# A change to a kernel

A Trainium2 kernel in raw Bass. Each change is traced through the code before it is run; then its result is given, and at the end why.

## The inputs

From the reference program:

~~~python
kernel_name = 'mk_prb_d2_jaxref_r8_2f1d19'
~~~

The reference program's inputs, by name, type and shape:

~~~text
L0_attn_x: float32 [8, 512, 128]
L0_attn_Wq: float32 [128, 128]
L0_attn_bq: float32 [128]
L0_attn_Wk: float32 [2, 128, 128]
L0_attn_bk: float32 [2, 128]
L0_attn_Wv: float32 [2, 128, 128]
L0_attn_bv: float32 [2, 128]
L0_attn_Wo: float32 [128, 128]
L0_attn_bo: float32 [128]
L0_attn_ln_g: float32 [128]
L0_attn_ln_b: float32 [128]
L0_ffn_router_w: float32 [8, 128]
L0_ffn_router_b: float32 [8]
L0_ffn_expert_w: float32 [8, 128, 128]
L0_ffn_expert_b: float32 [8, 128]
L1_attn_wq: float32 [128, 128]
L1_attn_wk: float32 [128, 128]
L1_attn_wv: float32 [128, 128]
L1_attn_wgq: float32 [128, 64]
L1_attn_wgk: float32 [128, 64]
L1_attn_wgv: float32 [128, 64]
L1_attn_r_out_w: float32 [64, 128]
L1_attn_gate_local_w: float32 [16, 8]
L1_attn_gate_remote_w: float32 [16, 8]
L1_attn_w_out: float32 [128, 128]
L1_ffn_gate_w: float32 [8, 128]
L1_ffn_w1: float32 [8, 128, 512]
L1_ffn_b1: float32 [8, 512]
L1_ffn_w2: float32 [8, 512, 128]
L1_ffn_b2: float32 [8, 128]
~~~

## The kernel

This version passes the check below. Parts that the changes do not touch are left out, as marked.

~~~python
from contextlib import ExitStack
import concourse.bass as bass
from concourse import mybir
F32 = mybir.dt.float32
BF16 = mybir.dt.bfloat16
I32 = mybir.dt.int32
ALU = mybir.AluOpType
ACT = mybir.ActivationFunctionType
AX = mybir.AxisListType.X
P = 128
EPS = 1e-5
NEG = -1e30
BAD_ROW = 1 << 20
class Chain:
    def __init__(self, eng, sem):
        self.eng, self.sem, self.n = eng, sem, 0
    def after(self, ins):
        ins.then_inc(self.sem, 1)
        self.n += 1
    def sync(self):
        self.eng.wait_ge(self.sem, self.n)
    def link(self, ins):
        self.after(ins)
        self.sync()
    def restart(self):
        self.sync()
        self.eng.sem_clear(self.sem)
        self.n = 0
def build(nc, d, out, sorted0, sorted1, ydram):
    B, S, C = d["L0_attn_x"].shape
    E = d["L0_ffn_router_w"].shape[0]
# ... lines 32 to 34 left out
    H, LH, HD, W, NL = 16, 8, 8, 32, 64
    T = S // P
    NT = B * T
    FC = F // P
# ... lines 39 to 41 left out
    NB = S // W
# ... lines 43 to 46 left out
    x_v = d["L0_attn_x"].rearrange("b (t p) c -> p (b t) c", p=P)
# ... lines 48 to 50 left out
    with ctx:
        def sb(name, shape, dt=F32):
            return ctx.enter_context(nc.sbuf_tensor(name, shape, dt))
        def sem(name):
            return ctx.enter_context(nc.semaphore(name))
        x_all = sb("x_all", [P, NT, C])
# ... lines 57 to 83 left out
        rwT = sb("rwT", [C, 2, E])
# ... lines 85 to 87 left out
        rb_bc = sb("rb_bc", [P, E])
# ... lines 89 to 91 left out
        bparts = sb("bparts", [1, 3, 3 * C], BF16)
# ... lines 93 to 104 left out
        lg = sb("lg", [P, NT, E])
# ... lines 106 to 115 left out
        gate = sb("gate", [P, 2, NT])
# ... lines 117 to 127 left out
        st_all = sb("st_all", [P, NT, 6])
        mean = sb("mean", [P, NT])
        nq = sb("nq", [P, NT])
        st4 = sb("st4", [P, T, 6])
        mv4 = sb("mv4", [P, T, 2])
        rstd = sb("rstd", [P, NT])
# ... lines 134 to 144 left out
        psum = ctx.enter_context(nc.psum_tensor("psum", [P, 8, 512], F32))
        s_x = sem("s_x")
# ... lines 147 to 153 left out
        s_chain = sem("s_chain")
        s_achain = sem("s_achain")
        s_tr = sem("s_tr")
        s_trc = sem("s_trc")
        s_split = sem("s_split")
        s_phase = sem("s_phase")
# ... lines 160 to 165 stand in the diff
        s_root = sem("s_root")
        s_rt = sem("s_rt")
        s_rex = sem("s_rex")
        s_rps = sem("s_rps")
        s_slot = sem("s_slot")
        s_sc = sem("s_sc")
# ... lines 172 to 174 left out
        def alone(eng):
            eng.sem_inc(s_alone, 1)
# ... lines 177 to 182 left out
        raw_r = view(2 * C, parts=E).rearrange("p (n c) -> p n c", n=2)
        raw_b = view(P, parts=E * FC)
        brow = view(3 * C, parts=1)
        bres = view(3 * C, parts=1)
        N_W = 15
        def load_list(eng, sem_, pairs):
# ... lines 189 to 196 stand in the diff
                (raw[:, 3:5, :], d["L0_attn_Wv"].rearrange("k o c -> o k c")),
                (raw[:, 5, :], d["L0_attn_Wo"]),
                (raw_r[:, 0, :], d["L0_ffn_router_w"]),
                (raw_r[:, 1, :], d["L1_ffn_gate_w"]),
                (raw_e, d["L0_ffn_expert_w"].rearrange("e o c -> o e c")),
                (raw_b, d["L1_ffn_b1"].rearrange("e (j f) -> (e j) f", f=P)),
                (lng[:, :], d["L0_attn_ln_g"].rearrange("(c o) -> c o", o=1)),
                (lnb[:, :], d["L0_attn_ln_b"].rearrange("(c o) -> c o", o=1)),
                (bo_row[:, :], d["L0_attn_bo"].rearrange("(o c) -> o c", o=1)),
                (brow[:, 0:C], d["L0_attn_bq"].rearrange("(o c) -> o c", o=1)),
# ... lines 207 to 212 stand in the diff
                v = dst.rearrange("(n p) c -> p n c", p=P)
                sp.dma_start(v, pre_row.unsqueeze(1).to_broadcast([P, dst.shape[0] // P, ROW])).then_inc(sem_, 16)
            load_list(sp, s_w2, [
                (glr[:, 0, :], d["L1_attn_gate_local_w"].rearrange("h e -> (h e)").partition_broadcast(P)),
                (glr[:, 1, :], d["L1_attn_gate_remote_w"].rearrange("h e -> (h e)").partition_broadcast(P)),
                (wq1[:, :], d["L1_attn_wq"]),
# ... lines 219 to 232 left out
        def setup_pool(g):
            ch = Chain(g, s_pool)
# ... lines 235 to 255 left out
            def keep(view, pattern, base, mult, fill=0.0, op=ALU.is_ge):
                ch.link(g.affine_select(out=view, in_=view, compare_op=op, fill=fill, base=base, pattern=pattern,
                                        channel_multiplier=mult))
# ... lines 259 to 283 left out
        def setup_pe(pe):
# ... lines 285 to 296 left out
            mm.then_inc(s_tr, 1)
            pe.wait_ge(s_trc, 1)
            pe.matmul(psum[:, 4, 0:C], lnb[:, 0:1].to_broadcast([C, P]), woT[:, :], start=True, stop=False)
            pe.wait_ge(s_split, 1)
            pe.matmul(psum[:, 4, 0:C], ones_row, bo_row[:, :], start=False, stop=True).then_inc(s_tr, 1)
        def setup_dve(v):
# ... lines 303 to 313 stand in the diff
                                     psum[:, 0, C:3 * C].rearrange("p (k c) -> p k c", k=NK),
                                     ident[:, :].unsqueeze(1).to_broadcast([P, NK, C]), ALU.add))
            ch.after(v.tensor_tensor(wvT[:, 0, :], psum[:, 0, 3 * C:4 * C], ident[:, :], ALU.add))
            ch.after(v.tensor_tensor(wvT[:, 1, :], psum[:, 1, 0:C], ident[:, :], ALU.add))
            ch.after(v.tensor_copy(rwT[:, :, :].rearrange("p a e -> p (a e)"), psum[:, 1, 2 * C:2 * C + 2 * E]))
            ch.after(v.tensor_scalar(wog[:, :], psum[:, 1, C:2 * C], lng[:, 0:1], None, ALU.mult))
# ... lines 320 to 327 left out
            ch.restart()
        def layer1_dve(v):
            ch = Chain(v, s_chain)
# ... lines 331 to 333 left out
            ch.after(v.tensor_scalar(head_m[:, :], head_m[:, :], SCORE, None, ALU.mult))
            ch.after(v.tensor_scalar(gk_m[:, :], block1[0:64, :], SCORE, None, ALU.mult))
            ch.after(v.tensor_scalar(wgk[:, :], wgk[:, :], NL / S, None, ALU.mult))
            ch.after(v.tensor_scalar(wgv[:, :], wgv[:, :], NL / S, None, ALU.mult))
            ch.after(v.tensor_scalar(wout[:, :], wout[:, :], 0.5, None, ALU.mult))
            ch.link(v.tensor_tensor(glr[:, :, :], glr[:, :, :], wq1[:, :].unsqueeze(1).to_broadcast([C, 2, C]),
                                    ALU.mult))
            ch.link(v.tensor_reduce(wg16[:, :, :], glr[:, :, :].rearrange("p a (h e) -> p a h e", e=HD), AX,
                                    ALU.add))
            ch.after(v.tensor_copy(wgate[:, :, :, :], wg16[:, :, :].unsqueeze(3).to_broadcast([C, 2, H, HD])))
            ch.restart()
        def batch(bt):
            return bt[0] + bt[1] * 2
        def two_deep(eng, stage):
            stage(eng, None, (0, 0))
            with eng.Fori(0, B // 2 - 1) as i:
                stage(eng, (0, i), (1, i))
# ... lines 351 to 428 stand in the diff
                    r = cur[0] % 2
                    k = batch(cur) + B * layer
                    pe.wait_ge(s_xn, k + 1)
                    pe.wait_ge(s_xT2, k + 1)
                    for t in range(T):
                        mm = pe.transpose(psum[:, r, t * P:(t + 1) * P], xns[r][:, t, :], ident[:, :])
# ... lines 435 to 453 stand in the diff
                    act.wait_ge(s_tp, k + 3)
                    act.wait_ge(s_lg, k + 1)
                    act.activation(xns_T[r], psum[:, r, :], ACT.Copy).then_inc(s_xT, 1)
                    act.activation(xnT_all[:, bass.ds(b * S, S)], psum[:, r, :], ACT.Copy).then_inc(s_xT2, 1)
        def bc_e(a):
            return a.unsqueeze(2).to_broadcast([P, NT, E])
# ... lines 460 to 467 stand in the diff
            v.engine_nop().then_inc(s_rt, 1)
            def first_of(dst, src, peak):
                ch.link(v.tensor_tensor(rc[:, :, :], src, bc_e(peak), ALU.is_equal))
                ch.link(v.tensor_tensor(rc[:, :, :], rc[:, :, :],
                                        desc[:, :].unsqueeze(1).to_broadcast([P, NT, E]), ALU.mult))
                ch.link(v.tensor_reduce(tie[:, :], rc[:, :, :], AX, ALU.max))
                ch.link(v.tensor_tensor(dst, rc[:, :, :], bc_e(tie[:, :]), ALU.is_equal))
            first_of(m1[:, :, :], lg[:, :, :], top[:, :])
            mask = m1
            if layer:
                ch.link(v.tensor_scalar(rd[:, :, :], m1[:, :, :], NEG, None, ALU.mult))
                ch.link(v.tensor_tensor(rd[:, :, :], rd[:, :, :], lg[:, :, :], ALU.add))
# ... lines 480 to 485 left out
            v.wait_ge(s_rex, layer + 1)
            ch.link(v.tensor_reduce(den[:, :], ex[:, :, :], AX, ALU.add))
            ch.link(v.reciprocal(gate[:, 0, :], den[:, :]))
            if layer:
                ch.link(v.tensor_tensor(rc[:, :, :], ex[:, :, :], m2[:, :, :], ALU.mult))
                ch.link(v.tensor_reduce(tie[:, :], rc[:, :, :], AX, ALU.add))
                ch.link(v.tensor_tensor(gate[:, 1, :], tie[:, :], gate[:, 0, :], ALU.mult))
            v.wait_ge(s_rps, layer + 1)
# ... lines 494 to 496 left out
            src, dst = ra, rc
            step = 1
            while step < NT:
                ch.after(v.tensor_copy(dst[:, 0:step, :], src[:, 0:step, :]))
                ch.link(v.tensor_tensor(dst[:, step:NT, :], src[:, step:NT, :], src[:, 0:NT - step, :], ALU.add))
                src, dst = dst, src
                step *= 2
            ch.link(v.tensor_copy(cnt[:, :], src[:, NT - 1, :]))
            ch.link(v.tensor_tensor(rd[:, :, :], src[:, :, :], tot, ALU.subtract))
# ... lines 506 to 508 left out
            ch.link(v.tensor_tensor(c3, cnt[:, :].unsqueeze(2).to_broadcast([P, E, NT]),
                                    big_t[:, :].unsqueeze(1).to_broadcast([P, E, NT]), ALU.is_gt))
# ... lines 511 to 519 left out
            ch.link(v.tensor_tensor(dst2[:, :], src2[:, :], cnt[:, :], ALU.subtract))
            ch.link(v.tensor_scalar(dst2[:, :], dst2[:, :], float(P), None, ALU.mult))
            ch.link(v.tensor_tensor(rd[:, :, :], rd[:, :, :], dst2[:, :].unsqueeze(1).to_broadcast([P, NT, E]),
                                    ALU.add))
            for c, m in ((0, m1), (1, m2))[:layer + 1]:
                ch.link(v.tensor_tensor(rc[:, :, :], rd[:, :, :], m[:, :, :], ALU.mult))
# ... lines 526 to 528 left out
            ch.link(v.tensor_tensor(c4, kidx[:, 0:nt].unsqueeze(2).to_broadcast([P, nt, E]),
                                    src2[:, :].unsqueeze(1).to_broadcast([P, nt, E]), ALU.is_ge))
            ch.link(v.tensor_reduce(kexp[:, 0:nt], c4, AX, ALU.add))
            ch.link(v.tensor_scalar(expert[:, layer, 0:nt], kexp[:, 0:nt], float(E - 1), None, ALU.min))
            ch.restart()
            v.engine_nop().then_inc(s_slot, 1)
        def routing_act(act, layer):
            act.wait_ge(s_rt, 3 * layer + 1)
            act.activation(ex[:, :, :], ra[:, :, :], ACT.Exp).then_inc(s_rex, 1)
        def routing_pe(pe, layer):
            pe.wait_ge(s_rt, 3 * layer + 2)
# ... lines 540 to 542 left out
        def scatter_pool(g, layer, choice, dst):
            g.wait_ge(s_slot, layer + 1)
            g.wait_ge(s_cp, B * (layer + 1) + 2)
            g.wait_ge(s_pre[layer], 16)
            for t in range(NT):
                g.indirect_dma_start(out=dst, out_offset=bass.IndirectOffsetOnAxis(ap=slot[:, choice, t:t + 1], axis=0),
# ... lines 549 to 585 left out
        (a_q, a_tqr, a_uqr, a_zqr, a_sqr, a_nsq, a_nsu, a_k, a_tkr, a_ukr, a_k2r, a_red, a_root, b_all) = (
            sem(n) for n in ("a_q a_tqr a_uqr a_zqr a_sqr a_nsq a_nsu a_k a_tkr a_ukr a_k2r a_red a_root "
# ... lines 588 to 621 left out
        def expert0(eng, grp, j):
            return eng.value_load(expert[0:1, 0, bass.ds(batch(grp) * 4 + j, 1)], min_val=0, max_val=E - 1)
        def group_pe_transposes(pe, grp):
            r = grp[0] % 2
            pe.wait_ge(g_ld[r], (uses(grp) + 1) * 16)
            alone(pe)
# ... lines 628 to 630 left out
        def group_pe_products(pe, grp):
            experts = [expert0(pe, grp, j) for j in range(4)]
            pe.wait_ge(g_xTr, batch(grp) + 1)
            alone(pe)
            pe.wait_ge(g_yr, batch(grp) + 1)
            alone(pe)
            for j in range(4):
                e = experts[j]
                pe.matmul(psum[:, 3, j * C:(j + 1) * C], g_xT[:, j * P:(j + 1) * P],
                          weT[:, bass.ds(e, 1), :].rearrange("p a f -> p (a f)"), start=True, stop=False)
                mm = pe.matmul(psum[:, 3, j * C:(j + 1) * C], ones_row,
                               eb_row[:, bass.ds(e, 1), :].rearrange("p a f -> p (a f)"), start=False, stop=True)
# ... lines 643 to 652 left out
        def group_pool(g, grp):
            r = grp[0] % 2
            g.wait_ge(g_yr, batch(grp) + 2)
            alone(g)
            for j in range(4):
                g.indirect_dma_start(out=ydram, out_offset=bass.IndirectOffsetOnAxis(
                    ap=g_x[r][:, j, C + 1:C + 2].bitcast(I32), axis=0), in_=g_y[r][:, j, :], in_offset=None,
                    bounds_check=ydram.shape[0] - 1, oob_is_err=False).then_inc(g_sc[r], 16)
        def feat_pe(pe, prev, cur):
            if cur:
                b, r = batch(cur), cur[0] % 2
                pe.wait_ge(a_ld[r], (cur[1] + (cur[0] // 2 + 1)) * 16)
                pe.wait_ge(a_uqr, b + 1)
                pe.matmul(psum[:, r, :], b3[:, 0:C], onesb[0:3, :], start=True, stop=False)
                pe.matmul(psum[:, r, :], wqT[:, :], a_xT[r], start=False, stop=True).then_inc(a_q, 1)
                pe.wait_ge(a_ukr, b + 1)
# ... lines 669 to 683 left out
        def feat_act(act, prev, cur):
            if cur:
                b, r = batch(cur), cur[0] % 2
                act.wait_ge(a_q, b + 1)
                act.wait_ge(a_zqr, b + 1)
                act.activation(a_uq[r], psum[:, r, :], ACT.Tanh, scale=0.5).then_inc(a_tqr, 1)
                act.wait_ge(a_k, b + 1)
                act.wait_ge(a_ukr, b + 1)
                act.activation(a_tk[r], keys_psum(r), ACT.Tanh, scale=0.5).then_inc(a_tkr, 1)
            if prev:
                b = batch(prev)
                act.wait_ge(a_ukr, b + 3)
                act.wait_ge(a_red, b + 1)
                act.activation(a_k2, a_uk[:, bass.ds(b * 2 * S, 2 * S)], ACT.Square, bias=1.0).then_inc(a_k2r, 1)
            if cur:
                b, r = batch(cur), cur[0] % 2
                act.wait_ge(a_uqr, b + 3)
                act.wait_ge(a_nsq, b)
                act.activation(a_sq[r], a_uq[r], ACT.Square, bias=1.0).then_inc(a_sqr, 1)
        def feat_dve(v, prev, cur):
            if cur:
                b, r = batch(cur), cur[0] % 2
                v.wait_ge(a_tqr, b + 1)
                v.scalar_tensor_tensor(out=a_uq[r], in0=a_uq[r], scalar=1.0, in1=psum[:, r, :], op0=ALU.add,
                                       op1=ALU.mult).then_inc(a_uqr, 1)
                v.wait_ge(a_uqr, b + 3)
                v.tensor_scalar(a_zqs[:, bass.ds(b * S, S)], a_uq[r], 1.0, None, ALU.add).then_inc(a_zqr, 1)
                v.wait_ge(a_tkr, b + 1)
                v.scalar_tensor_tensor(out=a_uk[:, bass.ds(b * 2 * S, 2 * S)], in0=a_tk[r], scalar=1.0,
                                       in1=keys_psum(r), op0=ALU.add, op1=ALU.mult).then_inc(a_ukr, 1)
            if prev:
                b, r = batch(prev), prev[0] % 2
                v.wait_ge(a_k2r, b + 1)
                v.tensor_reduce(a_nn[:, bass.ds(b * NN, NKN)], a_k2.rearrange("p (n e) -> p n e", e=HD), AX,
                                ALU.add).then_inc(a_red, 1)
                v.wait_ge(a_nsq, b + 2)
                v.tensor_copy(a_nn[:, bass.ds(b * NN + NKN, NQN)], psum[:, 6 + r, 0:NQN]).then_inc(a_nsu, 1)
        def roots_act(act):
            act.wait_ge(a_red, 1 + B)
            act.wait_ge(a_nsu, 2 + B)
            act.activation(a_nn, a_nn, ACT.Sqrt).then_inc(a_root, 1)
        def roots_dve(v):
# ... lines 726 to 728 left out
            v.wait_ge(a_zqr, 2 + B)
            v.wait_ge(a_sqr, B)
            v.sem_inc(b_all, 1)
        def state_pe(pe, three, two, one, grp):
# ... lines 733 to 750 left out
            if two:
                b, r = batch(two), two[0] % 2
                pe.wait_ge(b_bd, b + 1)
                alone(pe)
# ... lines 755 to 767 left out
            if one:
                b, r = batch(one), one[0] % 2
                pe.wait_ge(b_kh, b + 1)
                for k in range(NK):
                    for t in range(T):
                        mm = pe.matmul(psum[:, 0, k * NG:(k + 1) * NG], a_kh[r][:, t, k, :],
                                       xr_all[:, bass.ds(b * T + t, 1), 0:NG].rearrange("p a c -> p (a c)"),
# ... lines 775 to 777 left out
        def state_act(act, three, two, one, grp):
# ... lines 779 to 783 left out
            if three:
                b, r = batch(three), three[0] % 2
                act.wait_ge(b_rl, b + 1)
                for t in range(T):
                    ins = act.activation(a_on[:, t, :], a_o[r][:, t, :], ACT.Identity, bias=a_nb[:, t:t + 1],
                                         scale=a_rl[:, t:t + 1])
                ins.then_inc(b_on, 1)
# ... lines 791 to 803 left out
            if two:
                b = batch(two)
                act.wait_ge(b_ve, b + 1)
                act.activation(a_ve[:, :], a_ve[:, :], ACT.Sqrt).then_inc(b_sq, 1)
            group_results(act, grp)
        def state_dve(v, three, two, one, grp):
            ch = Chain(v, s_chain)
            if three:
                v.wait_ge(b_sq, batch(three) + 1)
                ch.link(v.reciprocal(a_rl[:, :], a_ve[:, :]))
                v.scalar_tensor_tensor(out=a_nb[:, :], in0=mv4[:, :, 0], scalar=-1.0, in1=a_rl[:, :], op0=ALU.mult,
                                       op1=ALU.mult).then_inc(b_rl, 1)
                v.wait_ge(b_rl, batch(three) + 1)
            if one:
                b, r = batch(one), one[0] % 2
                ch.after(v.reciprocal(a_kn[:, :], a_nn[:, bass.ds(b * NN, NKN)]))
                ch.after(v.reciprocal(a_rq[r][:, :], a_nn[:, bass.ds(b * NN + NKN, NQN)]))
            if two:
                b, r = batch(two), two[0] % 2
                v.wait_ge(b_st, b + 1)
                for k in range(NK):
                    ch.after(v.scalar_tensor_tensor(out=a_s[:, k, :], in0=bv_bc[:, k, :],
                                                    scalar=a_G[r][:, k, C:C + 1],
                                                    in1=psum[:, 2, 2 * C + k * C:2 * C + (k + 1) * C],
                                                    op0=ALU.mult, op1=ALU.add))
                ch.sync()
                ch.link(v.tensor_tensor(a_s[:, 0, :], a_s[:, 0, :], a_s[:, 1, :], ALU.mult))
                v.tensor_tensor(a_bd, a_s[:, 0, :], bmask[:, :, :].rearrange("p h e -> p (h e)"),
                                ALU.mult).then_inc(b_bd, 1)
                v.wait_ge(b_bd, b + 1)
            alone(v)
            ch.sync()
            if one:
                b, r = batch(one), one[0] % 2
                v.scalar_tensor_tensor(out=a_kh[r].rearrange("p t k (h e) -> p (t k h) e", e=HD),
                                       in0=a_uk[:, bass.ds(b * 2 * S, 2 * S)].rearrange("p (n e) -> p n e", e=HD),
                                       scalar=1.0, in1=a_kn[:, :].unsqueeze(2).to_broadcast([P, NKN, HD]),
                                       op0=ALU.add, op1=ALU.mult).then_inc(b_kh, 1)
                v.wait_ge(b_kh, b + 1)
            if two:
                b, r = batch(two), two[0] % 2
                v.wait_ge(b_out, b + 1)
                ch.link(v.tensor_tensor(a_o[r].rearrange("p t (h e) -> p (t h) e", e=HD),
                                        psum[:, 4, :].rearrange("p (h e) -> p h e", e=HD),
                                        a_rq[r][:, :].unsqueeze(2).to_broadcast([P, T * H, HD]), ALU.mult))
                for t in range(T):
                    ch.after(v.bn_stats(st4[:, t, :], a_o[r][:, t, :]))
# ... lines 851 to 854 left out
                v.tensor_scalar(a_ve[:, :], mv4[:, :, 1], EPS, None, ALU.add).then_inc(b_ve, 1)
            alone(v)
            ch.restart()
        def state_pool(g, three, two, one, grp):
            if three:
                b = batch(three)
                g.wait_ge(b_w, b + 2)
                alone(g)
                xb = x_all[:, bass.ds(b * T, T), :]
                g.tensor_tensor(xb, xb, a_w.rearrange("p (t c) -> p t c", t=T), ALU.add).then_inc(b_xu, 1)
            group_pool(g, grp)
        def states(eng, stage):
            stage(eng, None, None, (0, 0), (0, 0))
            stage(eng, None, (0, 0), (1, 0), (1, 0))
            with eng.Fori(0, B // 2 - 1) as i:
# ... lines 870 to 873 left out
        def bias_pool(g):
            g.wait_ge(s_bo, 1)
            g.wait_ge(s_phase, 6)
            with g.Fori(0, B) as b:
                xb = x_all[:, bass.ds(b * T, T), :]
                g.tensor_tensor(xb, xb, bo_bc[:, :].unsqueeze(1).to_broadcast([P, T, C]), ALU.add).then_inc(s_bo, 1)
# ... lines 880 to 890 left out
        def steps(eng, lead, lag, step):
            for k in range(-lead, RING):
                step(k, 0, k)
            with eng.Fori(1, NT1 // RING - 1) as i:
# ... lines 895 to 905 left out
        def ffn_sp(sp):
            sv = sorted1.rearrange("(n p) c -> p n c", p=P)
            def step(k, i, r):
                t = tile(k, i, r, -1)
                if t:
# ... lines 911 to 915 left out
                    sp.dma_start(f_w1[rr % 4], w1[:, bass.ds(e, 1), :].rearrange("p a f -> p (a f)")).then_inc(
                        f_w[rr % 4], 16)
                t = tile(k, i, r, 0)
                if t:
# ... lines 920 to 925 left out
                    sp.dma_start(f_x[rr], sv[:, bass.ds(n, 1), :].rearrange("p a c -> p (a c)")).then_inc(
# ... lines 927 to 957 left out
        def ffn_act(act):
            def step(k, i, r):
# ... lines 960 to 965 left out
                if t:
# ... lines 967 to 969 left out
                    for j in range(FC):
                        ins = act.activation(f_hT[rr % 4][:, j * P:(j + 1) * P],
                                             psum[:, 2 + rr % 2, j * P:(j + 1) * P], ACT.Relu,
                                             bias=b1T[:, bass.ds(e * FC + j, 1)])
                    ins.then_inc(f_hTr, 1)
# ... lines 975 to 999 left out
        def y0_loads(sp):
            for r in range(2):
                sp.wait_ge(g_sc[r], 64 * (NGR // 2))
            for b in range(B):
                if b >= 2:
                    sp.wait_ge(s_yu, b - 1)
                sp.dma_start(yl[b % 2], y_v[:, 0, b * T:(b + 1) * T, :]).then_inc(s_yl[b % 2], 16)
        start_views()
        W2 = 2 * W
        XP = W + S
# ... lines 1010 to 1074 left out
        def attn1_init(g):
            ch = Chain(g, s_pool)
# ... lines 1077 to 1099 left out
        def attn1_pe(pe, prev, cur, nxt):
# ... lines 1101 to 1131 left out
            def scores(u):
                o, rdy = begin(acc(f"S{u}", cur))
                if u < 8:
                    if u == 0:
                        pe.wait_ge(c_qr, batch(cur) + 1)
                    pe.matmul(o, selq[:, :, :].rearrange("p h q -> p (h q)"),
                              lmask[:, 0 if u == 0 else 1, :, :].rearrange("p k j -> p (k j)").unsqueeze(1)
                              .to_broadcast([P, G, 2 * W2]), start=True, stop=False, skip_group_check=True)
# ... lines 1140 to 1145 left out
                else:
# ... lines 1147 to 1150 left out
                    pe.matmul(o, selr[:, :], gmask[:, t, :].unsqueeze(1).to_broadcast([P, LH, NL]), start=True,
# ... lines 1152 to 1188 left out
            def tail(name):
                if not prev:
                    return
                if name == "remT":
                    pe.wait_ge(c_remr, batch(prev) + 1)
                    o, rdy = begin(pt_bank("remT", prev))
                    alone(pe)
# ... lines 1196 to 1228 left out
        def attn1_act(act, prev, cur, nxt):
# ... lines 1230 to 1233 left out
            def queries(heads):
                o, free = bank(acc("Q", nxt))
                for h in heads:
                    ins = act.activation(c_q[:, :, h, :], o.rearrange("p (n q) -> p n q", n=NB), ACT.Copy,
                                         scale=head_m[:, h:h + 1])
                if G - 1 in heads:
                    ins.then_inc(free, 1)
            def keys(groups):
                o, free = bank(acc("K", nxt))
                for g in groups:
                    ins = act.activation(c_kz[:, g, W:XP], o, ACT.Copy, scale=row_m[:, g:g + 1])
                if G - 1 in groups:
                    ins.then_inc(free, 1)
                    act.wait_ge(free, acc("K", nxt)[3] + 1)
                    act.sem_inc(c_qr, 1)
            def gates(name, dst):
                o, free = bank(acc(name, cur))
                act.activation(dst, o, ACT.Tanh, scale=0.5).then_inc(free, 1)
                if name == "gr":
                    act.wait_ge(free, acc("gr", cur)[3] + 1)
                    act.sem_inc(c_tr_, 1)
            def window_values(hf, bt):
                o, free = bank(acc(f"V{hf}", bt))
                ov = o.rearrange("p (j g e) -> p j g e", j=4, g=G)
                for bb in range(2):
                    row = slice(64 * bb, 64 * bb + 64)
                    ins = act.activation(c_v[row, 4 * hf:4 * hf + 4, :, bb, 0:W], ov[row, :, :, :], ACT.Copy)
                ins.then_inc(free, 1)
                act.wait_ge(free, acc(f"V{hf}", bt)[3] + 1)
                act.sem_inc(c_vr[hf], 1)
            def latent_queries():
# ... lines 1265 to 1267 left out
                act.sem_inc(c_gqr, 1)
            def latent_values():
                o, free = bank(acc("GV", cur))
                ov = o[:, 0:LAT].rearrange("p (j b e) -> p j b e", j=LH // 2, b=2)
                for bb in range(2):
                    row = slice(64 * bb, 64 * bb + 64)
                    ins = act.activation(c_gv[row, :, bb, 0:HD], ov[row, :, bb, :], ACT.Copy)
                ins.then_inc(free, 1)
                act.wait_ge(free, acc("GV", cur)[3] + 1)
                act.sem_inc(c_vr[2], 1)
            def tail():
# ... lines 1279 to 1281 left out
                act.sem_inc(c_rTr, 1)
# ... lines 1283 to 1287 left out
            for s in range(U):
# ... lines 1289 to 1292 left out
                if bt:
# ... lines 1294 to 1296 left out
                    act.sem_inc(c_pTr, 1)
# ... lines 1298 to 1320 left out
        def attn1_dve(v, prev, cur, nxt):
            ch = Chain(v, s_chain)
# ... lines 1323 to 1332 left out
            def latent_keys():
                o, free = bank(pt_bank("GK", cur))
                v.tensor_tensor(c_gk[0:LAT, :, :], o[0:LAT, 0:NL].unsqueeze(1).to_broadcast([LAT, LH, NL]),
                                gk_m[:, 0:LH].unsqueeze(2).to_broadcast([LAT, LH, NL]), ALU.mult).then_inc(free, 1)
                v.wait_ge(free, pt_bank("GK", cur)[3] + 1)
                v.sem_inc(c_gkr, 1)
            def joined():
                o, free = bank(acc("remo", prev))
                v.scalar_tensor_tensor(out=c_cb, in0=c_tr, scalar=1.0, in1=o, op0=ALU.add,
                                       op1=ALU.mult).then_inc(free, 1)
                v.wait_ge(free, acc("remo", prev)[3] + 1)
                v.tensor_tensor(c_cb, c_cb, c_lg, ALU.add).then_inc(c_cbr, 1)
            def onto_stream():
                o, free = bank(acc("out", prev))
                xb = x_all[:, bass.ds(batch(prev) * T, T), :]
                v.tensor_tensor(xb, xb, o.rearrange("p (t c) -> p t c", t=T), ALU.add).then_inc(free, 1)
            def normalise(u, bt):
# ... lines 1350 to 1354 left out
                ch.link(v.reciprocal(c_rs, ov[:, :, e]))
                if u < 8:
                    ch.link(v.tensor_tensor(c_rm, c_rs.unsqueeze(2).to_broadcast([P, 8, G]),
                                            row_m[:, :].unsqueeze(1).to_broadcast([P, 8, G]), ALU.mult))
                    v.tensor_tensor(c_z[u // 4][:, u % 4 * 2:u % 4 * 2 + 2, :, :]
                                    .rearrange("p k g (h e) -> p (k g) h e", h=G),
                                    ov[:, :, 0:W].rearrange("p n (h e) -> p n h e", h=G),
                                    c_rm.unsqueeze(3).to_broadcast([P, 8, G, HD]), ALU.mult).then_inc(c_zr, 1)
                    v.wait_ge(c_zr, batch(bt) * 8 + (u + 1))
                    v.sem_inc(ofree, 1)
                else:
                    v.tensor_tensor(c_rem[:, u - 8, :].rearrange("p (h e) -> p h e", h=LH), ov[:, :, 0:HD],
                                    c_rs.unsqueeze(2).to_broadcast([P, LH, HD]), ALU.mult).then_inc(ofree, 1)
                    v.wait_ge(ofree, o_bank(u, bt)[3] + 1)
            def gated(hf, bt):
# ... lines 1370 to 1373 left out
                v.scalar_tensor_tensor(out=c_lg[:, h2], in0=c_tl[:, h2], scalar=1.0,
                                       in1=o[:, 0:S // 2], op0=ALU.add, op1=ALU.mult).then_inc(free, 1)
# ... lines 1376 to 1378 left out
            for s in range(U):
                if cur:
# ... lines 1381 to 1385 left out
                    v.tensor_tensor(c_sx[s % 2].rearrange("p (n j) -> p n j", n=8), sv,
                                    c_mx.unsqueeze(2).to_broadcast([P, 8, W2]), ALU.subtract).then_inc(c_sxr, 1)
                    v.wait_ge(c_sxr, batch(cur) * U + (s + 1))
                    v.sem_inc(free, 1)
# ... lines 1390 to 1399 left out
                if s == 2 and prev:
                    v.sem_inc(c_remr, 1)
# ... lines 1402 to 1406 left out
            alone(v)
            ch.restart()
        def attn1(eng, stage):
            stage(eng, None, None, (0, 0))
            stage(eng, None, (0, 0), (1, 0))
            with eng.Fori(0, B // 2 - 1) as i:
# ... lines 1413 to 1428 left out
        def last_sp(sp):
# ... lines 1430 to 1437 left out
            for b in range(B):
# ... lines 1439 to 1441 left out
                sp.dma_start(out_v[:, b * T:(b + 1) * T, :], x_all[:, b * T:(b + 1) * T, :]).then_inc(s_out, 16)
            sp.wait_ge(s_out, 16 * B)
        def last_act(act):
            with act.Fori(0, B // Z) as i:
                for r in range(Z):
                    b = i * Z + r
                    act.wait_ge(z_ld[r], (i + 1) * 32)
                    for t in range(T):
                        ins = act.activation(z_y[r][:, 0, t, :], z_y[r][:, 0, t, :], ACT.Copy,
                                             scale=gate[:, 0, bass.ds(b * T + t, 1)])
                    ins.then_inc(z_s, 1)
        def last_dve(v):
            ch = Chain(v, s_chain)
            with v.Fori(0, B // Z) as i:
                for r in range(Z):
                    b = i * Z + r
                    v.wait_ge(z_ld[r], (i + 1) * 32)
                    for t in range(T):
                        n = b * T + t
                        xt = x_all[:, bass.ds(n, 1), :].rearrange("p a c -> p (a c)")
                        ch.after(v.scalar_tensor_tensor(out=xt, in0=z_y[r][:, 1, t, :],
                                                        scalar=gate[:, 1, bass.ds(n, 1)], in1=xt,
                                                        op0=ALU.mult, op1=ALU.add))
                    v.wait_ge(z_s, b + 1)
                    alone(v)
                    ch.sync()
                    xb = x_all[:, bass.ds(b * T, T), :]
                    v.tensor_tensor(xb, xb, z_y[r][:, 0, :, :], ALU.add).then_inc(z_x, 1)
                    ch.restart()
        block = ctx.enter_context(nc.Block())
        @block.sync
        def _(sp):
            setup_loads(sp)
            late_loads(sp)
            sp.wait_ge(s_split, 2)
            for k in range(3):
                sp.dma_start(b3[k:k + 1, :], bparts[:, k, :]).then_inc(s_b3, 16)
# ... lines 1479 to 1490 left out
        def _(g):
# ... lines 1492 to 1494 left out
            states(g, state_pool)
            attn1_init(g)
            scatter_pool(g, 1, 0, sorted1)
            ids1(g)
            scatter_pool(g, 1, 1, sorted1)
# ... lines 1500 to 1506 stand in the diff
            routing_act(act, 0)
            two_deep(act, feat_act)
# ... lines 1509 to 1515 stand in the diff
            act.wait_ge(c_init, 1)
            attn1(act, attn1_act)
            phase_end(act, 5)
            ffn_act(act)
# ... lines 1520 to 1535 stand in the diff
            two_deep(v, feat_dve)
            roots_dve(v)
            states(v, state_dve)
# ... lines 1539 to 1546 stand in the diff
            attn1(v, attn1_dve)
            phase_end(v, 5)
            v.wait_ge(s_w3, 48)
            ffn_dve(v)
            last_dve(v)
        @block.tensor
# ... lines 1553 to 1578 left out
def kernel(**inputs):
# ... lines 1580 to 1589 left out
    rows = shape[0] * shape[1]
    experts = inputs["L0_ffn_router_w"].shape[0]
    out = nc.dram_tensor("out_0_dram", shape, F32, kind="ExternalOutput").ap()
    sorted0 = nc.dram_tensor("sorted0", (rows + experts * P, shape[2] + 2), F32, kind="Internal").ap()
    sorted1 = nc.dram_tensor("sorted1", (2 * rows + experts * P, shape[2] + 2), F32, kind="Internal").ap()
    ydram = nc.dram_tensor("ydram", (2 * rows, shape[2]), F32, kind="Internal").ap()
# ... lines 1596 to 1598 left out
~~~

## The check

Each version is built for the chip and then run in the instruction-level simulator with its race detector on. The run must end, and the outputs must be finite and agree with the reference within bounds. A version can fail by a data race, a semaphore race, a deadlock, NaN or inf, wrong values, a read of memory that it has not written, or a refusal by the build. The simulator fills memory that was never written with NaN and refuses most reads of bytes that still belong to an earlier tile. The race detector takes semaphore waits and drains, with what follows from them, as order. Queue order serves between TensorE's matmuls and transposes, except in the row-tile case below; on another engine it does not order a compute instruction's write after an earlier compute instruction's read, whatever the distance. It also counts as data races, when nothing orders them, two engines on one PSUM bank and 32-partition quadrant, reads included; two matmuls from different row tiles of one tiling mode into one bank and quadrant; and two Pool instructions in which different Q7 cores both read or both write the same 16 partitions, the cores being counted from each operand's start partition. A wait on an engine's compute instruction covers its earlier compute instructions. Most reads of SBUF or PSUM bytes last written under another tensor's name are refused, padding included.

## Change 1, to the kernel above

~~~diff
--- before.py
+++ after.py
@@ -160,6 +160,7 @@
         s_xn = sem("s_xn")
         s_tp = sem("s_tp")
         s_xT = sem("s_xT")
+        s_lgu = sem("s_lgu")
         s_lg = sem("s_lg")
         s_cp = sem("s_cp")
         s_stat = sem("s_stat")
@@ -189,8 +190,6 @@
             for dst, src in pairs:
                 eng.dma_start(dst, src).then_inc(sem_, 16)
         def setup_loads(sp):
-            for b in range(B):
-                sp.dma_start(x_all[:, b * T:(b + 1) * T, :], x_v[:, b * T:(b + 1) * T, :]).then_inc(s_x, 16)
             load_list(sp, s_w, [
                 (raw[:, 0, :], d["L0_attn_Wq"]),
                 (raw[:, 1:3, :], d["L0_attn_Wk"].rearrange("k o c -> o k c")),
@@ -207,6 +206,8 @@
                 (brow[:, C:3 * C], d["L0_attn_bk"].rearrange("(o k) c -> o (k c)", o=1)),
                 (bv_bc[:, :, :], d["L0_attn_bv"].partition_broadcast(P)),
                 (rb_bc[:, :], d["L0_ffn_router_b"].partition_broadcast(P))])
+            for b in range(B):
+                sp.dma_start(x_all[:, b * T:(b + 1) * T, :], x_v[:, b * T:(b + 1) * T, :]).then_inc(s_x, 16)
         N_W2 = 11
         def late_loads(sp):
             def prefill(dst, sem_):
@@ -303,11 +304,6 @@
             ch = Chain(v, s_chain)
             v.memset(ones_row, 1.0).then_inc(s_split, 1)
             v.wait_ge(s_w, 16 * N_W)
-            ch.link(v.tensor_copy(bparts[:, 0, :], brow[:, :]))
-            ch.link(v.tensor_tensor(bres[:, :], brow[:, :], bparts[:, 0, :], ALU.subtract))
-            ch.link(v.tensor_copy(bparts[:, 1, :], bres[:, :]))
-            ch.link(v.tensor_tensor(bres[:, :], bres[:, :], bparts[:, 1, :], ALU.subtract))
-            v.tensor_copy(bparts[:, 2, :], bres[:, :]).then_inc(s_split, 1)
             v.wait_ge(s_tr, 1)
             ch.after(v.tensor_tensor(wqT[:, :], psum[:, 0, 0:C], ident[:, :], ALU.add))
             ch.after(v.tensor_tensor(wkT[:, :].rearrange("p (k c) -> p k c", k=NK),
@@ -351,78 +347,80 @@
                 stage(eng, (1, i), (2, i))
             stage(eng, (B - 2, 0), (B - 1, 0))
             stage(eng, (B - 1, 0), None)
+        def biases_dve(v):
+            ch = Chain(v, s_chain)
+            ch.link(v.tensor_copy(bparts[:, 0, :], brow[:, :]))
+            ch.link(v.tensor_tensor(bres[:, :], brow[:, :], bparts[:, 0, :], ALU.subtract))
+            ch.link(v.tensor_copy(bparts[:, 1, :], bres[:, :]))
+            ch.link(v.tensor_tensor(bres[:, :], bres[:, :], bparts[:, 1, :], ALU.subtract))
+            v.tensor_copy(bparts[:, 2, :], bres[:, :]).then_inc(s_split, 1)
+            v.wait_ge(s_split, 2)
+            ch.restart()
         start_views(8200)
         xns = [view(T * C).rearrange("p (t c) -> p t c", t=T) for _ in range(2)]
         xns_T = [view(T * P) for _ in range(2)]
         yl = [view(T * C).rearrange("p (t c) -> p t c", t=T) for _ in range(2)]
         s_yl = [sem(f"s_yl{r}") for r in range(2)]
         s_yu = sem("s_yu")
-        def norm_dve_stats(v, layer):
-            ch = Chain(v, s_chain)
-            with v.Fori(0, B // 2) as i:
-                for r in range(2):
-                    b = i * 2 + r
-                    t0 = b * T
-                    if layer:
-                        v.wait_ge(s_yl[r], 16 * (i + 1))
-                        for t in range(T):
-                            xt = x_all[:, bass.ds(t0 + t, 1), :].rearrange("p a c -> p (a c)")
-                            g1 = gate[:, 0, bass.ds(t0 + t, 1)]
-                            ch.after(v.scalar_tensor_tensor(out=xt, in0=yl[r][:, t, :], scalar=g1, in1=xt,
-                                                            op0=ALU.mult, op1=ALU.add))
-                        ch.sync()
-                        v.sem_inc(s_yu, 1)
-                    for t in range(T):
-                        xt = x_all[:, bass.ds(t0 + t, 1), :].rearrange("p a c -> p (a c)")
-                        ch.after(v.bn_stats(st_all[:, bass.ds(t0 + t, 1), :].rearrange("p a c -> p (a c)"), xt))
-                    ch.restart()
-            me, qe, mo, qo = (st_all[:, :, k] for k in (1, 2, 4, 5))
-            ch.after(v.tensor_tensor(mean[:, :], me, mo, ALU.add))
-            ch.after(v.tensor_tensor(rstd[:, :], me, mo, ALU.subtract))
-            ch.link(v.tensor_tensor(nq[:, :], qe, qo, ALU.add))
-            ch.link(v.tensor_tensor(rstd[:, :], rstd[:, :], rstd[:, :], ALU.mult))
-            ch.after(v.tensor_scalar(mean[:, :], mean[:, :], 0.5, None, ALU.mult))
-            ch.link(v.scalar_tensor_tensor(out=rstd[:, :], in0=rstd[:, :], scalar=C / 4.0, in1=nq[:, :],
-                                           op0=ALU.mult, op1=ALU.add))
-            v.tensor_scalar(rstd[:, :], rstd[:, :], 1.0 / C, EPS, ALU.mult, ALU.add).then_inc(s_stat, 1)
-            ch.restart()
-            v.wait_ge(s_root, layer + 1)
-            ch.link(v.reciprocal(rstd[:, :], rstd[:, :]))
-            ch.restart()
-        def norm_dve_rows(v, layer):
-            def rows(i):
-                for r in range(2):
-                    b = i * 2 + r
-                    k = B * layer + b
-                    v.wait_ge(s_tp, k + 1)
-                    v.wait_ge(s_cp, k + 1)
-                    for t in range(T):
-                        xt = x_all[:, bass.ds(b * T + t, 1), :].rearrange("p a c -> p (a c)")
-                        ins = v.tensor_scalar(xns[r][:, t, :], xt, mean[:, bass.ds(b * T + t, 1)],
-                                              rstd[:, bass.ds(b * T + t, 1)], ALU.subtract, ALU.mult)
-                    ins.then_inc(s_xn, 1)
+        s_xT2 = sem("s_xT2")
+        s_rn = sem("s_rn")
+        NP2 = B // 2
+        def norm_dve(v, layer):
+            def statistics(i):
+                ch = Chain(v, s_chain)
+                tiles = [i * 2 * T + t for t in range(2 * T)]
+                if layer:
+                    for t, n in enumerate(tiles):
+                        if t % T == 0:
+                            v.wait_ge(s_yl[t // T], 16 * (i + 1))
+                        xt = x_all[:, bass.ds(n, 1), :].rearrange("p a c -> p (a c)")
+                        ch.after(v.scalar_tensor_tensor(out=xt, in0=yl[t // T][:, t % T, :],
+                                                        scalar=gate[:, 0, bass.ds(n, 1)], in1=xt,
+                                                        op0=ALU.mult, op1=ALU.add))
+                    ch.sync()
+                    v.sem_inc(s_yu, 2)
+                else:
+                    v.wait_ge(s_x, 16 * 2 * (i + 1))
+                for n in tiles:
+                    xt = x_all[:, bass.ds(n, 1), :].rearrange("p a c -> p (a c)")
+                    ch.after(v.bn_stats(st_all[:, bass.ds(n, 1), :].rearrange("p a c -> p (a c)"), xt))
+                ch.sync()
+                me, qe, mo, qo = (st_all[:, bass.ds(i * 2 * T, 2 * T), k] for k in (1, 2, 4, 5))
+                m, rs, q = (a[:, bass.ds(i * 2 * T, 2 * T)] for a in (mean, rstd, nq))
+                ch.after(v.tensor_tensor(m, me, mo, ALU.add))
+                ch.after(v.tensor_tensor(rs, me, mo, ALU.subtract))
+                ch.link(v.tensor_tensor(q, qe, qo, ALU.add))
+                ch.link(v.tensor_tensor(rs, rs, rs, ALU.mult))
+                ch.link(v.scalar_tensor_tensor(out=rs, in0=rs, scalar=C / 4.0, in1=q, op0=ALU.mult, op1=ALU.add))
+                v.tensor_scalar(rs, rs, 1.0 / C, EPS, ALU.mult, ALU.add).then_inc(s_stat, 1)
+                ch.restart()
+            def copies(i):
                 for r in range(2):
                     b = i * 2 + r
                     v.wait_ge(s_xn, B * layer + b + 1)
                     v.tensor_copy(xr_all[:, bass.ds(b * T, T), 0:C], xns[r]).then_inc(s_cp, 1)
-            def logits(i):
-                for r in range(2):
-                    b = i * 2 + r
-                    v.wait_ge(s_lg, B * layer + b + 3)
-                    o = lg[:, bass.ds(b * T, T), :]
-                    src = psum[:, 2 + r, 0:T * E].rearrange("p (t e) -> p t e", t=T)
-                    if layer:
-                        v.tensor_copy(o, src).then_inc(s_lgu, 1)
-                    else:
-                        v.tensor_tensor(o, src, rb_bc[:, :].unsqueeze(1).to_broadcast([P, T, E]),
-                                        ALU.add).then_inc(s_lgu, 1)
-            rows(0)
-            with v.Fori(1, B // 2) as i:
-                rows(i)
-                logits(i - 1)
-            logits(B // 2 - 1)
-        s_lgu = sem("s_lgu")
-        s_xT2 = sem("s_xT2")
+            def scales(i):
+                ch = Chain(v, s_chain)
+                m, rs = (a[:, bass.ds(i * 2 * T, 2 * T)] for a in (mean, rstd))
+                v.wait_ge(s_root, NP2 * layer + i + 1)
+                ch.link(v.reciprocal(rs, rs))
+                v.scalar_tensor_tensor(out=m, in0=m, scalar=-0.5, in1=rs, op0=ALU.mult,
+                                       op1=ALU.mult).then_inc(s_rn, 1)
+                ch.restart()
+            statistics(0)
+            scales(0)
+            with v.Fori(1, NP2) as i:
+                statistics(i)
+                copies(i - 1)
+                scales(i)
+            copies(NP2 - 1)
+            v.wait_ge(s_lg, B * (layer + 1) + 2)
+            src = psum[:, 2, 0:NT * E].rearrange("p (t e) -> p t e", t=NT)
+            if layer:
+                v.tensor_copy(lg[:, :, :], src).then_inc(s_lgu, 1)
+            else:
+                v.tensor_tensor(lg[:, :, :], src, rb_bc[:, :].unsqueeze(1).to_broadcast([P, NT, E]),
+                                ALU.add).then_inc(s_lgu, 1)
         def norm_pe(pe, layer):
             def stage(pe, prev, cur):
                 if cur:
@@ -435,19 +433,29 @@
                     mm.then_inc(s_tp, 1)
                 if prev:
                     r = prev[0] % 2
-                    k = batch(prev) + B * layer
-                    pe.wait_ge(s_xT, k + 1)
-                    pe.wait_ge(s_lgu, k + 1)
+                    b = batch(prev)
+                    pe.wait_ge(s_xT, b + (B * layer + 1))
                     for t in range(T):
-                        mm = pe.matmul(psum[:, 2 + r, t * E:(t + 1) * E], xns_T[r][:, t * P:(t + 1) * P],
-                                       rwT[:, layer, :], start=True, stop=True)
+                        mm = pe.matmul(psum[:, 2, bass.ds(b * (T * E) + t * E, E)],
+                                       xns_T[r][:, t * P:(t + 1) * P], rwT[:, layer, :], start=True, stop=True)
                     mm.then_inc(s_lg, 1)
             two_deep(pe, stage)
-        def norm_act_root(act, layer):
-            act.wait_ge(s_stat, layer + 1)
-            act.activation(rstd[:, :], rstd[:, :], ACT.Sqrt).then_inc(s_root, 1)
         def norm_act(act, layer):
-            with act.Fori(0, B // 2) as i:
+            with act.Fori(0, NP2) as i:
+                pair_ = bass.ds(i * 2 * T, 2 * T)
+                act.wait_ge(s_stat, NP2 * layer + i + 1)
+                act.activation(rstd[:, pair_], rstd[:, pair_], ACT.Sqrt).then_inc(s_root, 1)
+                act.wait_ge(s_rn, NP2 * layer + i + 1)
+                for r in range(2):
+                    b = i * 2 + r
+                    k = B * layer + b
+                    act.wait_ge(s_tp, k + 1)
+                    act.wait_ge(s_cp, k + 1)
+                    for t in range(T):
+                        n = bass.ds(b * T + t, 1)
+                        ins = act.activation(xns[r][:, t, :], x_all[:, n, :].rearrange("p a c -> p (a c)"),
+                                             ACT.Identity, bias=mean[:, n], scale=rstd[:, n])
+                    ins.then_inc(s_xn, 1)
                 for r in range(2):
                     b = i * 2 + r
                     k = B * layer + b
@@ -460,8 +468,7 @@
         def routing_dve(v, layer):
             ch = Chain(v, s_chain)
             nt = NT1 if layer else NT0
-            for r in range(2):
-                v.wait_ge(s_lgu, B * (layer + 1) + 2)
+            v.wait_ge(s_lgu, layer + 1)
             ch.link(v.tensor_reduce(top[:, :], lg[:, :, :], AX, ALU.max))
             ch.after(v.tensor_tensor(ra[:, :, :], lg[:, :, :], bc_e(top[:, :]), ALU.subtract))
             ch.sync()
@@ -1500,7 +1507,6 @@
             ffn_pool(g)
         @block.scalar
         def _(act):
-            norm_act_root(act, 0)
             phase_end(act, 1)
             norm_act(act, 0)
             phase_end(act, 2)
@@ -1509,7 +1515,6 @@
             roots_act(act)
             states(act, state_act)
             phase_end(act, 3)
-            norm_act_root(act, 1)
             norm_act(act, 1)
             phase_end(act, 4)
             routing_act(act, 1)
@@ -1520,16 +1525,15 @@
             last_act(act)
         @block.vector
         def _(v):
-            for s, n in [(s_lgu, 2), (s_tp, 2), (s_lg, 2), (s_xT2, 2), (s_cp, 2), (a_uqr, 2), (a_zqr, 2), (a_ukr, 2),
+            for s, n in [(s_tp, 2), (s_lg, 2), (s_xT2, 2), (s_cp, 2), (a_uqr, 2), (a_zqr, 2), (a_ukr, 2),
                          (a_nsu, 2), (a_nsq, 1), (a_red, 1), (b_w, 1), (b_xu, 1), (g_yr, 1)] + [
                     (q, 1) for q in c_free + c_pfree + c_ofree]:
                 v.sem_inc(s, n)
-            v.wait_ge(s_x, 16 * B)
-            norm_dve_stats(v, 0)
             setup_dve(v)
             phase_end(v, 1)
-            norm_dve_rows(v, 0)
+            norm_dve(v, 0)
             phase_end(v, 2)
+            biases_dve(v)
             routing_dve(v, 0)
             layer1_dve(v)
             v.wait_ge(s_bo, 1 + B)
@@ -1539,8 +1543,7 @@
             phase_end(v, 3)
             v.wait_ge(s_sc, 16 * NT)
             v.wait_ge(b_xu, 1 + B)
-            norm_dve_stats(v, 1)
-            norm_dve_rows(v, 1)
+            norm_dve(v, 1)
             phase_end(v, 4)
             routing_dve(v, 1)
             v.wait_ge(c_init, 1)
~~~

### Trace

1. The hunks, in order:
 - `s_lgu` is declared earlier.
 - The loads of `x_all` move behind the weight list on SP, still on `s_x`.
 - The bias split (`brow`, `bres`, `bparts`, second `s_split` increment) leaves `setup_dve` and becomes `biases_dve`.
 - `norm_dve_stats` and `norm_dve_rows` become `norm_dve`, which works in batch pairs on `st_all`, `mean`, `rstd`, `nq`, with `s_x`, `s_stat`, `s_root`, `s_rn`, `s_yu`, `s_cp`.
 - Logits of all batches go to PSUM bank 2, with one evacuation per layer.
 - `norm_act` takes the root per pair and writes `xns`. `norm_act_root` goes.
 - `routing_dve` waits `s_lgu` at `layer + 1`.
 - The initial `s_lgu` increment of 2 and `v.wait_ge(s_x, 16 * B)` go. The calls are reordered.

2. Does moving the bias split starve a waiter? SP waits `s_split` 2 only after `setup_loads` and `late_loads`; PE setup needs only 1, from the memset. DVE now raises 2 after `phase_end(v, 2)`. `bias_pool` waits `s_phase` 6 for two phases, which fits three engines without SP. The printed phases therefore do not need SP. `brow` is covered by the `s_w` wait, which stays on DVE. In `biases_dve` four links take `s_chain` to 4, the last copy is held by `v.wait_ge(s_split, 2)`, and `restart` clears after a wait. No cycle in the printed lines.

3. Are `brow` and `bres` overwritten before the late split? `xns`, `xns_T` and `yl` start at 8200 in the shared views; the base of the setup views is left out, so overlap cannot be settled in numbers. The feature writers come behind PE feature work that uses `b3`, loaded after the split; the wait on `s_b3` itself is left out. Nothing printed shows a fault.

4. Pair handshake, layer 0. Pair 0: `statistics(0)` raises `s_stat` to 1; ACT waits 1, does the square root, raises `s_root` to 1; DVE `scales(0)` waits 1 and raises `s_rn` to 1; ACT waits 1 and writes `xns`. Pair 1: DVE does statistics, then `copies(0)`, which waits `s_xn` 1 and 2. ACT has issued both before waiting on anything of pair 1. The last pair gives counts of NP2; layer 1 adds `NP2 * layer`. No cycle here.

5. Can ACT overwrite `xns[r]` early? For k = 0 and 1 `s_tp` and `s_cp` hold the initial 2, so waits for 1 and 2 pass. At k = 2 the waits are for 3: transposes of batch 0 and copy of batch 0 have completed. At k = B - 1 they want B, which is 2 + (B - 2), reached by batch B - 3 in the same slot. Closed by `act.wait_ge(s_tp, k + 1)` and `act.wait_ge(s_cp, k + 1)`.

6. Does PE advance? Batch 0 transposes once `s_xn` is 1. ACT then finds `s_tp` at 3 and writes `xns_T[0]`, raising `s_xT`. PE does batch 1's transposes first (`s_xn` 2 already given), then logits of batch 0 on `s_xT` 1. For k = 2, `act.wait_ge(s_lg, k + 1)` wants 3, which batch 0's logits give. The chain moves.

7. Bank 2: the last column is NT*E. The routing subtracts a `tot` shaped like `lg`, whose source is left out; by the printed input shapes NT*E is 32 * 8 = 256, within the 512 columns of the bank. Each matmul has `start=True, stop=True` on its own columns. The Trainium skill's PSUM page says `first_mm` clears bits and not data, so earlier batches' logits stay. DVE reads after `s_lg` reaches `B * (layer + 1) + 2`: the initial 2 plus every increment so far. No matmul of that layer is then open, so no bank conflict there.

8. Values: `m = me + mo`, later `-0.5 * m * rs`, which is minus mean times rstd. ACT computes `rs * x + m`. The variance is `(C/4 (me-mo)^2 + qe + qo) / C + EPS`, as before. In-place chains are held by `ch.link` and `s_root`. `rs` and `q` reach the `scalar_tensor_tensor` after links. Values agree.

9. Layer 1 loads: `s_yl[r]` has a load of its own parity; the next load to slot r waits `s_yu` at `b - 1`. `v.sem_inc(s_yu, 2)` after pair 0 lets b = 2 (1) and b = 3 (2) go. One load per semaphore is in flight, so `16 * (i + 1)` names one load. `s_lgu` gives 1 in layer 0 and 2 in layer 1, matching the routing wait.

10. Layer 0 loads. SP issues, with no wait between them:
 `for b in range(B): sp.dma_start(x_all[...]).then_inc(s_x, 16)`
 All B loads count on one `s_x`. The old wait was `16 * B`, the full total, which only all of them can reach. The new wait is
 `v.wait_ge(s_x, 16 * 2 * (i + 1))`.
 At i = 0 it asks for 32; a middle trip i = 1 asks for 64; only the last trip, i = NP2 - 1, asks for 16 * B.

11. Can 32 be met without loads 0 and 1? Each load adds 16 in up to sixteen separate increments from DMA engines. The Trainium skill's DMA page states that completion is not FIFO per issuing engine, and that when DMAs in flight share a semaphore a wait for a partial total can pass before the earlier one has landed, since a later one fills the count. Here batch 0 may have 15 increments, batch 1 16 and batch 2 one: the sum is 32 with a part of batch 0 outstanding. `bn_stats` on `x_all[:, 0]` then reads it.

12. Does another wait cover the loads? On DVE the only earlier load wait is `s_w`, on different DMAs. A full `s_w` says nothing about the x loads, issued behind it. `phase_end(v, 1)` gathers engines whose printed work does not wait on `s_x`; SP is held by no `s_x` wait either. Time passing during setup is likely to let all loads land, yet elapsed time is not an order for the detector. The ring loads elsewhere use one semaphore per slot (`a_ld[r]`, `f_w[rr % 4]`, `z_ld[r]`), which this stream lacks. So the wait is one that different increments can meet, followed by an unordered read of `x_all`.

13. Weighing: handshakes, formulas and slot reuse close. The one fault found is the partial wait on `s_x`, present from the first trip of `statistics` on every schedule, because no B loads are ordered among themselves. It is met at the wait, before any data access, so a semaphore race is forecast ahead of a data race on `x_all`. The remaining doubt is how strictly DMAs of a single queue are treated, and the unprinted view bases.

Verdict before the run: it fails with a semaphore race (chance of passing: 20 in 100).

### Result

The version failed with a semaphore race.

~~~text
SemaphoreRace: DVE (I-4014) waits for semaphore $100 s_x >= 32, which can be met by SP (I-67) (incremented it to 16), SP (I-68) (incremented it to 32) and also by SP (I-73) (incremented it to 112), SP (I-74) (incremented it to 128): on hardware the wait may pass after either.
~~~

## Trying a fix

Steps 10 and 11 found this fault: the DVE wait `s_x >= 32` counts SP's I-67 and I-68, but I-73 and I-74 are unordered with them. Later pairs must be issued behind earlier completions, which keeps the pairwise statistics.

~~~diff
--- before.py
+++ after.py
@@ -208,4 +208,6 @@
                 (rb_bc[:, :], d["L0_ffn_router_b"].partition_broadcast(P))])
             for b in range(B):
+                if b and b % 2 == 0:
+                    sp.wait_ge(s_x, 16 * b)
                 sp.dma_start(x_all[:, b * T:(b + 1) * T, :], x_v[:, b * T:(b + 1) * T, :]).then_inc(s_x, 16)
         N_W2 = 11
~~~

SP waits for 32, 64 and 96 before issuing the next pair, so each DVE threshold counts exactly the loads already issued, and every uncounted increment is ordered after them. Late loads start later, but the x loads wait on no engine, so no deadlock cycle arises. The remaining risk is a second fault hidden behind this early one, in the unprinted view bases, the late bias split or the shared bank 2. Chance of passing: 83 in 100.

The patched version passed the check.

The run confirms that ordering each pair behind the last removes the race; it was not run on a chip. "counts exactly the loads already issued" is false for a late DVE wait: SP may have issued one or more later pairs by then, but only after its own wait on the counted increments. This cures the fault and gives up overlap between pairs of loads. Waiting for `16 * B` on DVE would also do.

## Why change 1 failed

The Trainium skill's DMA page gives the deciding rule: DMAs in flight that share a semaphore let a partial wait pass early. The kernel before the change shared `s_x` too, and was protected by `v.wait_ge(s_x, 16 * B)`, the full total. A chip would be exposed as well: that page reports stale data on trn2 from such a wait. How often setup work would hide it here is not run.

The trace in hindsight. The forecast was right about the failure and its kind. Steps 10 and 11 decided it, and step 12 found no other printed wait on the loads.

Steps 2, 3, 7 and 12 leaned on left-out lines: `phase_end`, the view bases, the `tot` source and the `b3` wait. The doubt in step 13, how strictly DMAs of a single queue are treated, is settled for this wait: the message lets later SP loads meet the wait in place of earlier ones. The patched version's pass shows that the moved bias split and the single logits evacuation from bank 2 satisfy the check. No second fault was named.

To carry over. When a wait for all of a set of DMAs on one semaphore is split into waits for partial totals, check each partial total for increments that it does not count. Each of those must be ordered after the wait or after the increments that the wait counts. If an uncounted load can be in flight together with a counted one, the total does not tell which load has landed.
